# A change to a kernel

A Trainium2 kernel in raw Bass. Each change is traced through the code before it is run; then its result is given, and at the end why.

## The inputs

From the reference program:

~~~python
kernel_name = 'mk_macaron_d2_jaxref_r4_fb6e44'
~~~

The reference program's inputs, by name, type and shape:

~~~text
L0_attn_x: float32 [4, 1024, 256]
L0_attn_W_attn: float32 [768, 256]
L0_attn_W_proj: float32 [256, 256]
L0_ffn_kernel: float32 [256, 256]
L0_ffn_bias: float32 [256]
L0_ffn_a: float32 [256, 16]
L0_ffn_b: float32 [16, 256]
L1_attn_W_qkv: float32 [768, 256]
L1_attn_W_out: float32 [256, 256]
L1_attn_b_out: float32 [256]
L1_ffn_r1_w: float32 [128, 262]
L1_ffn_r1_b: float32 [128]
L1_ffn_r2_w: float32 [32, 128]
L1_ffn_w_up: float32 [32, 1024, 256]
L1_ffn_w_down: float32 [32, 256, 512]
L1_ffn_a_up: float32 [16, 256, 256]
L1_ffn_a_down: float32 [16, 256, 128]
~~~

## The kernel

This version passes the check below. Parts that the changes do not touch are left out, as marked.

~~~python
import collections
import itertools
from contextlib import ExitStack
import concourse.bass as bass
from concourse import mybir
ALU = mybir.AluOpType
ACT = mybir.ActivationFunctionType
F32 = mybir.dt.float32
BF16 = mybir.dt.bfloat16
I32 = mybir.dt.int32
AX_X = mybir.AxisListType.X
RMAX = bass.bass_isa.ReduceOp.max
P = 128
BATCH, SEQ, C = 4, 1024, 256
TOKENS = BATCH * SEQ
TILES = TOKENS // P
# ... lines 17 to 23 left out
class Stage:
    def __init__(self, nc, name):
        self.nc, self.name, self.ctx, self.sems = nc, name, ExitStack(), []
    def sb(self, name, shape, dt=F32):
        return self.ctx.enter_context(self.nc.sbuf_tensor(f"{self.name}_{name}", shape, dt))
    def sem(self, name):
        self.sems.append(self.nc.alloc_semaphore(name=f"{self.name}_{name}"))
        return self.sems[-1]
# ... lines 32 to 35 left out
class Chain:
    def __init__(self, eng, sem):
        self.eng, self.sem, self.base, self.n = eng, sem, 0, 0
    def link(self, ins):
        ins.then_inc(self.sem, 1)
        self.n += 1
        self.eng.wait_ge(self.sem, self.base + self.n)
    def enter(self, turn, per):
        self.outer, self.per = self.base + self.n, per
        self.base, self.n = turn * per + self.outer, 0
    def leave(self, turns):
        assert self.n == self.per, (self.n, self.per)
        self.base, self.n = self.outer + turns * self.per, 0
# ... lines 49 to 59 left out
    chain.link(nc.vector.scalar_tensor_tensor(out=tmp, in0=tmp, scalar=0.25, in1=tmp, op0=ALU.mult, op1=ALU.mult))
# ... lines 61 to 76 left out
def first_ffn(nc, s, o, w_dram, b_dram, a_dram, lora_b_dram, x_dram):
    st = Stage(nc, "ffn1")
    sb, sem = st.sb, st.sem
# ... lines 80 to 97 left out
    full, taken = banks.full, banks.taken
# ... lines 99 to 108 left out
    with nc.Block(no_gpsimd_drain=True) as block:
        @block.sync
        def _(sp):
# ... lines 112 to 116 left out
            for g in range(1, GROUPS):
                sp.dma_start(s.x[:, GT * g:GT * g + GT, :], x_view[g]).then_inc(x_in[g], 16)
                if g == 1:
                    sp.dma_start(bias_raw[:], b_dram.rearrange("(o c) -> o c", o=1).broadcast_to([P, C])).then_inc(bias_in, 16)
        @block.gpsimd
        def _(pool):
# ... lines 123 to 126 left out
            nc.gpsimd.affine_select(out=s.ident[:], in_=s.ident[:], compare_op=ALU.not_equal, fill=1.0,
                                    base=0, pattern=[[-1, P]], channel_multiplier=1).then_inc(ident_made, 1)
            chain.link(nc.gpsimd.memset(mask_f[:], 0.0))
            for level in range(7):
                n, size, at = 64 >> level, 4 << level, P - (P >> level)
                for half in range(2):
                    v = mask_f[:, half * P + at:half * P + at + n]
                    chain.link(nc.gpsimd.affine_select(out=v, in_=v, compare_op=ALU.is_ge, fill=MASKED,
                                                       base=half * P - size + 1, pattern=[[-size, n]],
                                                       channel_multiplier=1))
            for half in range(2):
                v = mask_f[:, half * P + P - 1:half * P + P]
                nc.gpsimd.affine_select(out=v, in_=v, compare_op=ALU.is_ge, fill=MASKED, base=half * P - 2 * P + 1,
                                        pattern=[[0, 1]], channel_multiplier=1).then_inc(mask_made, 1)
# ... lines 141 to 146 left out
            chain.link(nc.gpsimd.affine_select(out=o.tail_count[:, BT - 1:BT], in_=o.tail_count[:, BT - 1:BT],
                                               compare_op=ALU.is_ge, fill=2.0, base=P - 2, pattern=[[0, 1]],
                                               channel_multiplier=-1))
            chain.link(nc.gpsimd.affine_select(out=o.head_sum[:], in_=o.head_sum[:], compare_op=ALU.is_ge, fill=0.0,
                                               base=0, pattern=[[-HD, HEADS // CC]], channel_multiplier=1))
            chain.link(nc.gpsimd.affine_select(out=o.head_sum[:], in_=o.head_sum[:], compare_op=ALU.is_ge, fill=0.0,
                                               base=HD - 1, pattern=[[HD, HEADS // CC]], channel_multiplier=-1))
# ... lines 154 to 166 left out
            def bias(g):
# ... lines 168 to 170 left out
                nc.gpsimd.tensor_tensor(xg, xg, s.ffn_bias[:].rearrange("p (o c) -> p o c", o=1)
                                        .broadcast_to([P, GT, C]), ALU.add).then_inc(biased, 1)
# ... lines 173 to 184 left out
        def _(v):
# ... lines 186 to 214 left out
            nc.vector.tensor_copy(top_row[:], top[:].broadcast_to([1, P])).then_inc(top_made, 1)
# ... lines 216 to 258 left out
        def _(pe):
# ... lines 260 to 297 left out
        def _(act):
# ... lines 299 to 333 left out
HEADS, HD = 16, 16
QUAD = 4
# ... lines 336 to 347 left out
        self.bank, self.n, self.per = bank, n, per
# ... lines 349 to 352 left out
class Banks:
    def __init__(self, st):
        self.full = [st.sem(f"bank{b}_full") for b in range(8)]
        self.taken = [st.sem(f"bank{b}_taken") for b in range(8)]
        self.per = [0] * 8
    def start(self, eng):
        for count in self.full + self.taken:
            eng.sem_inc(count, 1)
# ... lines 361 to 371 left out
    sb = o.st.sb
# ... lines 373 to 387 left out
    at = (b * SC + j) * n
    return o.v_aug[:, at:at + n].rearrange("p (h d) -> p h d", d=HD + 1)
def load_quad(sp, o, n, k_hat, q_hat, landed):
    b, q = n // QUADS, n % QUADS
    rows = slice(q * QUAD * HD, (q + 1) * QUAD * HD)
    for i, part in enumerate(K_PARTS):
        sp.dma_start(k_hat[i * HD:(i + 1) * HD], o.k_parts[b, part, rows].rearrange("(h d) t -> d h t", d=HD)).then_inc(landed, 16)
    for i, part in enumerate(Q_PARTS):
        sp.dma_start(q_hat[i * HD:(i + 1) * HD], o.q_parts[b, part, rows].rearrange("(h d) t -> d h t", d=HD)).then_inc(landed, 16)
def attention_front(nc, s, o, wqkv_dram):
    st = Stage(nc, "attnf")
    sb, sem = st.sb, st.sem
# ... lines 400 to 413 left out
    full, taken = banks.full, banks.taken
    ring = iter(range(10 ** 6))
# ... lines 416 to 438 left out
        sem(n) for n in ("w_in", "dve", "pool_chain", "normed", "tails_made", "sets_made"))
# ... lines 440 to 443 left out
    with nc.Block(no_gpsimd_drain=True) as block:
        @block.sync
        def _(sp):
            banks.start(sp)
            sp.dma_start(w[:], wqkv_dram.rearrange("(k p) f -> p k f", p=P)).then_inc(w_in, 16)
            for b in range(BATCH):
# ... lines 450 to 457 left out
                last = u_vt[b, BT // 2 - 1]
# ... lines 459 to 470 left out
        def _(pool):
# ... lines 472 to 487 left out
        def _(v):
# ... lines 489 to 520 left out
            def split(b, x, uses, parts, out_sem, done):
# ... lines 522 to 526 left out
                nc.vector.tensor_copy(parts[:, 0], x).then_inc(done, 1)
                v.wait_ge(done, NPART * b + 1)
                chain.link(nc.vector.tensor_tensor(r, x, parts[:, 0], ALU.subtract))
                nc.vector.tensor_copy(parts[:, 1], r).then_inc(done, 1)
                v.wait_ge(done, NPART * b + 2)
                nc.vector.tensor_tensor(parts[:, 2], r, parts[:, 1], ALU.subtract).then_inc(done, 1)
                v.wait_ge(done, NPART * b + 3)
# ... lines 534 to 563 left out
        def _(pe):
# ... lines 565 to 620 left out
        def _(act):
# ... lines 622 to 659 left out
def attention_main(nc, s, o, wproj_dram, router_drams):
    st = Stage(nc, "attnm")
    sb, sem = st.sb, st.sem
# ... lines 663 to 675 left out
    on = tail_v
# ... lines 677 to 680 left out
    A_TILES = [(0, 1), (2, 3), (4,), (5,), (6,), (7,)]
# ... lines 682 to 684 left out
        at = {}
# ... lines 686 to 693 left out
        at = backs()
# ... lines 695 to 714 left out
    full, taken = banks.full, banks.taken
# ... lines 716 to 739 left out
        sem(n) for n in ("dve", "probs_used", "m_split", "tl_ready", "tail_exp", "weighted", "tailv_made", "on_made", "ones_made"))
# ... lines 741 to 744 left out
    with nc.Block(no_gpsimd_drain=True) as block:
        @block.sync
        def _(sp):
# ... lines 748 to 774 left out
        def _(pool):
# ... lines 776 to 793 left out
        def _(v):
            chain = Chain(v, dve)
            def highest(n, h, t):
                u, tiles = u_a[n, h, t], A_TILES[t]
# ... lines 798 to 823 left out
            def weigh(b):
                z = b % 2
                v.wait_ge(tail_exp, b + 1)
                nc.vector.tensor_tensor(tail_p[:, z], tail_p[:, z], o.tail_count[:].rearrange("p (t o) -> p t o", o=1)
                                        .broadcast_to([P, BT, HEADS]), ALU.mult).then_inc(weighted, 1)
# ... lines 829 to 870 left out
        def _(pe):
# ... lines 872 to 972 left out
        def _(act):
# ... lines 974 to 1024 left out
EXPERTS, INTER, GROUPS_A, A_INTER = 32, 512, 16, 128
CAP = int(1.25 * TOKENS / EXPERTS)
SLOTS = EXPERTS * CAP
SCALE_A = 0.05
HIDDEN = C // 2
STATS = 5
PAIRS = (INTER + A_INTER) // P
EQ = 4
ST_TILES = EQ * CAP // P
SLOT_TILES = SLOTS // P
ROW = C + 16
SPARE = ST_TILES * P
QUADS_E = EXPERTS // EQ
VALUES = 2
HALF = EXPERTS // 2
PARTS = P // HALF
PT = TILES // PARTS
COLS = PT * P
HIGH = [4 ** k for k in range(6, -1, -1)]
LOW = [4 ** k for k in range(7, -1, -1)]
ROUNDS = len(HIGH) + len(LOW)
FETCH = [(0, 4), (1, 2), (3,)]
TAIL = EQ
SIDE, HOTS = 4, 8
class RouterSetup:
    def __init__(self, st, s, drams):
        self.s, self.drams = s, drams
        self.loaded, self.pool_chain = st.sem("loaded"), st.sem("router_chain")
        self.mean_w = st.sb("mean_w", [P, HIDDEN])
        self.ints = st.sb("ints", [P, P], I32)
        self.mine = st.sb("mine", [P, P], F32)
    def load(self, sp):
        s, loaded, mean_w = self.s, self.loaded, self.mean_w
        r1_dram, r1s_dram, mean_dram, r1b_dram, r2_dram = self.drams
        sp.dma_start(s.r1[:], r1_dram.rearrange("(k p) h -> p k h", p=P)).then_inc(loaded, 16)
        sp.dma_start(s.r1s[:], r1s_dram).then_inc(loaded, 16)
        sp.dma_start(mean_w[:], mean_dram.rearrange("(o h) -> o h", o=1).broadcast_to([P, HIDDEN])).then_inc(loaded, 16)
        sp.dma_start(s.r1b[:], r1b_dram.rearrange("(h o) -> h o", o=1)).then_inc(loaded, 16)
        sp.dma_start(s.r2[:], r2_dram).then_inc(loaded, 16)
    def constants(self, nc, pool):
        s, ints, pool_chain = self.s, self.ints, self.pool_chain
        chain = Chain(pool, pool_chain)
        at = 0
        for out, pattern, base, step in ((s.e_down, [[-1, EXPERTS]], EXPERTS, 0),
                                         (s.tile_no, [[1, 2 * TILES]], 0, 0), (s.row_no, [[0, 1]], 1, 1)):
            n = pattern[0][1]
            chain.link(nc.gpsimd.iota(ints[:, at:at + n], pattern, base=base, channel_multiplier=step))
            chain.link(nc.gpsimd.tensor_copy(out[:], ints[:, at:at + n]))
            at += n
        chain.link(nc.gpsimd.iota(ints[:, at:at + ST_TILES], [[P, ST_TILES]], base=TOKENS + 1, channel_multiplier=1))
        chain.link(nc.gpsimd.tensor_copy(s.spare_no[:], ints[:, at:at + ST_TILES]))
        chain.link(nc.gpsimd.tensor_copy(self.mine[:, 0:HALF], s.ident[:, 0:HALF]))
        for j in range(1, PARTS):
            chain.link(nc.gpsimd.tensor_tensor(self.mine[:, 0:HALF], self.mine[:, 0:HALF], s.ident[:, HALF * j:HALF * (j + 1)], ALU.add))
        chain.link(nc.gpsimd.tensor_copy(s.same_e[:].rearrange("p (j e) -> p j e", e=HALF), self.mine[:, 0:HALF].rearrange(
            "p (o e) -> p o e", o=1).broadcast_to([P, PARTS, HALF])))
        chain.link(nc.gpsimd.tensor_copy(s.fold[:], s.ident[:, 0:VALUES * HALF]))
        for j in range(1, P // (VALUES * HALF)):
            chain.link(nc.gpsimd.tensor_tensor(s.fold[:], s.fold[:], s.ident[:, VALUES * HALF * j:VALUES * HALF * (j + 1)], ALU.add))
        chain.link(nc.gpsimd.iota(ints[:, 0:P], [[1, P]], base=1, channel_multiplier=0))
        chain.link(nc.gpsimd.tensor_copy(self.mine[:], ints[:, 0:P]))
# ... lines 1086 to 1091 left out
        chain.link(nc.gpsimd.iota(ints[:, at:at + 4], [[1, 4]], base=0, channel_multiplier=0))
        chain.link(nc.gpsimd.tensor_copy(s.tries_no[:], ints[:, at:at + 4]))
        chain.link(nc.gpsimd.memset(s.may_under[:, 0:1], float(CAP - TOKENS) / PARTS))
        chain.link(nc.gpsimd.memset(s.may_under[:, 1:2], float(2 * CAP - TOKENS - TOKENS // 2) / PARTS))
        chain.link(nc.gpsimd.memset(s.may_under[:, 2:3], float(2 * CAP - TOKENS) / PARTS))
        chain.link(nc.gpsimd.memset(s.limit[:, 0:1], float(TOKENS - CAP)))
        chain.link(nc.gpsimd.memset(s.limit[:, 1:3], float(TOKENS - 2 * CAP)))
    def fold_mean(self, nc, v):
        s, loaded, mean_w = self.s, self.loaded, self.mean_w
        v.wait_ge(loaded, 80)
# ... lines 1102 to 1104 left out
def alloc_moe(nc, s):
    sb = nc.alloc_sbuf_tensor
    s.r1 = sb("r1", [P, CC, HIDDEN], F32)
    s.r1s = sb("r1s", [STATS, HIDDEN], F32)
    s.r1b = sb("r1b", [HIDDEN, 1], F32)
    s.r2 = sb("r2", [HIDDEN, EXPERTS], F32)
    s.e_down = sb("e_down", [P, EXPERTS], F32)
    s.tile_no = sb("tile_no", [P, 2 * TILES], F32)
    s.row_no = sb("row_no", [P, 1], F32)
    s.spare_no = sb("spare_no", [P, ST_TILES], F32)
    s.same_e = sb("same_e", [P, P], F32)
    s.before_e = sb("before_e", [P, P], F32)
    s.same_b = sb("same_b", [P, P], BF16)
    s.twice_b = sb("twice_b", [P, P], BF16)
    s.half = sb("half", [P, TILES], F32)
    s.tiny = sb("tiny", [P, 1], F32)
    s.tries_no = sb("tries_no", [P, 4], F32)
    s.may_under = sb("may_under", [P, 3], F32)
    s.limit = sb("limit", [P, 3], F32)
    s.fold = sb("fold", [P, VALUES * HALF], F32)
    s.xn_rows = nc.dram_tensor("xn_rows", (TOKENS, ROW), F32, kind="Internal").ap()
    s.x_sum = nc.dram_tensor("x_sum", (TOKENS + SPARE, C), F32, kind="Internal").ap()
class Moe:
    def __init__(self, nc, s, name, up_dram, down_dram, aup_dram, adown_dram, out=None):
# ... lines 1129 to 1138 left out
        self.of_pick = st.sb("of_pick", [P, QUADS_E, ST_TILES, 2])
        self.gather_i = st.sb("gather_i", [P, SLOT_TILES], I32)
        self.scatter_i = st.sb("scatter_i", [P, QUADS_E * 2 * ST_TILES], I32)
        self.up_in, self.down_in = ([st.sem(f"{n}_in{k}") for k in range(EQ)] for n in ("up", "down"))
        self.a_up_in, self.a_down_in = ([st.sem(f"a_{n}_in{k}") for k in range(EQ // 2)] for n in ("up", "down"))
        self.x_kept = st.sem("x_kept")
        self.total = s.x_sum if out is None else out
    def make_choices(self, nc, s):
# ... lines 1147 to 1150 left out
        self.picked, self.numbered = st.sem("picked"), st.sem("numbered")
        self.choices = [Choice(nc, s, self, 0)]
        self.choices.append(Choice(nc, s, self, 1, self.choices[0]))
        self.xg = st.sb("xg", [P, 2, ST_TILES, ROW])
        self.x_in = [[st.sem(f"x_in{q}_{i}") for i in range(len(FETCH))] for q in range(2)]
        self.rows = s.xn_rows
    def gather(self, pool, quad):
        q = quad % 2
        for i, tiles in enumerate(FETCH):
            for k in tiles:
                at = quad * ST_TILES + k
                pool.indirect_dma_start(self.xg[:, q, k, :], None, self.rows,
                                        bass.IndirectOffsetOnAxis(ap=self.gather_i[:, at:at + 1], axis=0),
                                        bounds_check=TOKENS - 1, oob_is_err=True).then_inc(self.x_in[q][i], 16)
    def load_up(self, sp, e, k):
        sp.dma_start(self.w_up[k][:], self.drams[0][bass.ds(e, 1)].rearrange("o p c j -> (o p) c j")).then_inc(self.up_in[k], 16)
    def load_down(self, sp, e, k):
        sp.dma_start(self.w_down[k][:], self.drams[1][bass.ds(e, 1)].rearrange("o p c j -> (o p) c j")).then_inc(self.down_in[k], 16)
    def load_a_up(self, sp, g, k):
        sp.dma_start(self.a_up[k][:], self.drams[2][bass.ds(g, 1)].rearrange("o p c j -> (o p) c j")).then_inc(self.a_up_in[k], 16)
    def load_a_down(self, sp, g, k):
        sp.dma_start(self.a_down[k][:], self.drams[3][bass.ds(g, 1)].rearrange("o p j -> (o p) j")).then_inc(self.a_down_in[k], 16)
class Choice:
    def __init__(self, nc, s, m, half, earlier=None):
        self.nc, self.s, self.m, self.half = nc, s, m, half
        st, name = m.st, f"c{half}_"
        def sb(n, shape, dt=F32):
            return st.sb(name + n, shape, dt)
        self.score, self.above = sb("score", [P, COLS]), sb("above", [P, COLS])
        if earlier is None:
# ... lines 1181 to 1187 left out
        self.steps, self.level, self.quota, self.one = (sb(n, [P, 1]) for n in ("steps", "level", "quota", "one"))
        self.count, self.base = sb("count", [P, 2]), sb("base", [P, 2])
        self.pos = sb("pos", [P, 2, TILES], BF16)
        self.by_place = sb("by_place", [P, CAP])
        self.quads = QUADS_E // 2
        self.tiles = SLOT_TILES // 2
# ... lines 1194 to 1200 stand in the diff
            st.sem(name + n) for n in (
                "scored", "score_turned", "score_copied", "halved", "high_made", "low_made", "tried", "parted", "counted", "signed",
                "totaled", "tied", "offset", "placed", "place_turned", "pos_made", "valued", "hot_made", "slotted", "copied", "listed",
                "rows_known", "slots_made", "dve"))
        self.bank, self.score_bank = 4, 6 + half
    def of_half(self, rows):
        return rows[:, :, HALF * self.half:HALF * (self.half + 1)]
    def bind(self, v):
        self.chain = Chain(v, self.dve)
    def scores(self, v, missed, prob, groups=range(PT)):
        for g in groups:
            tiles = slice(g, TILES, PT)
            self.nc.vector.scalar_tensor_tensor(
                out=self.above[:, g * P:(g + 1) * P].rearrange("p (j e) -> p j e", e=HALF), in0=self.of_half(missed)[:, tiles],
                scalar=4.0, in1=self.of_half(prob)[:, tiles], op0=ALU.mult, op1=ALU.add).then_inc(self.scored, 1)
    def halves(self, v):
        nc = self.nc
        v.wait_ge(self.score_copied, 1)
        bits = self.score[:].bitcast(I32)
        nc.vector.memset(self.one[:], 1.0)
        nc.vector.tensor_scalar(self.n_above[:].bitcast(I32), bits, 16, None, ALU.arith_shift_right).then_inc(self.halved, 1)
        nc.vector.tensor_scalar(self.n_equal[:].bitcast(I32), bits, 0xFFFF, None, ALU.bitwise_and).then_inc(self.halved, 1)
# ... lines 1223 to 1246 left out
    def decide(self, v, k, split):
# ... lines 1248 to 1254 left out
        nc.vector.scalar_tensor_tensor(out=self.tries[:], in0=self.steps[:].broadcast_to([P, 4]), scalar=float((HIGH + LOW)[k]),
                                       in1=self.ahead[:], op0=ALU.mult, op1=ALU.add).then_inc(self.tried, 1)
    def ties(self, v):
# ... lines 1258 to 1260 left out
        nc.vector.tensor_scalar(self.above[:], self.score[:], self.level[:], None, ALU.is_gt, ALU.add, accum_out=self.count[:, 0:1])
        nc.vector.tensor_scalar(self.equal[:], self.score[:], self.level[:], None, ALU.is_equal, ALU.add,
                                accum_out=self.count[:, 1:2]).then_inc(self.tied, 1)
    def scan(self, v, i):
        nc, s = self.nc, self.s
        if i == 0:
            v.wait_ge(self.offset, 1)
            nc.vector.tensor_scalar(self.quota[:], s.ps[:, self.bank, 4:5], -1.0, float(CAP), ALU.mult, ALU.add)
            self.chain.link(nc.vector.tensor_copy(self.base[:], s.ps[:, self.bank, 6:8]))
        ones = self.one[:].broadcast_to([P, COLS])
        out, of = ((self.n_above, self.above), (self.n_equal, self.equal))[i]
        self.chain.link(nc.vector.tensor_tensor_scan(out[:], ones, of[:], self.base[:, i:i + 1], ALU.mult, ALU.add))
# ... lines 1273 to 1292 left out
    def hots(self, v, n):
# ... lines 1294 to 1297 left out
        self.nc.vector.tensor_tensor(
            self.m.hot[:, i, t // SIDE:(t + HOTS) // SIDE], self.m.place_no[:].rearrange("p (o n) q -> p o n q", o=1).broadcast_to(shape),
            self.pos[:, i, t:t + HOTS].rearrange("p (b o q) -> p b o q", o=1, q=SIDE).broadcast_to(shape),
            ALU.is_equal).then_inc(self.hot_made, 1)
    def lists(self, v):
        nc, s, m, chain = self.nc, self.s, self.m, self.chain
        of_pick = m.of_pick[:, self.quads * self.half:self.quads * (self.half + 1)]
        gather_i = m.gather_i[:, self.tiles * self.half:self.tiles * (self.half + 1)]
        scatter_i = m.scatter_i[:, 2 * self.tiles * self.half:2 * self.tiles * (self.half + 1)]
        held, token, added, spare = self.held, self.token, self.added, self.spare
        v.wait_ge(self.listed, 1)
        by_quad = held[:].rearrange("p n (q k) -> p n q k", k=ST_TILES)
# ... lines 1310 to 1316 left out
        of_quad = token[:].rearrange("p (q k) -> p q k", k=ST_TILES)
        first, second = of_pick[:, :, :, 0], of_pick[:, :, :, 1]
        chain.link(nc.vector.scalar_tensor_tensor(out=token[:], in0=held[:, 0], scalar=float(P), in1=held[:, 1],
                                                  op0=ALU.mult, op1=ALU.add))
        chain.link(nc.vector.tensor_scalar(second, of_quad, float(TOKENS), None, ALU.is_gt))
        chain.link(nc.vector.scalar_tensor_tensor(out=of_quad, in0=second, scalar=-float(TOKENS), in1=of_quad,
                                                  op0=ALU.mult, op1=ALU.add))
        nc.vector.tensor_scalar(gather_i, token[:], -1.0, 0.0, ALU.add, ALU.max).then_inc(self.rows_known, 1)
# ... lines 1325 to 1335 stand in the diff
            in1=spare_no, op0=ALU.is_equal, op1=ALU.mult))
        nc.vector.scalar_tensor_tensor(
            out=scatter_i, in0=added[:].rearrange("p q i k -> p (q i k)"), scalar=-1.0,
            in1=spare[:].rearrange("p q i k -> p (q i k)"), op0=ALU.add, op1=ALU.add).then_inc(self.slots_made, 1)
    def lows(self, pool):
        pool.wait_ge(self.halved, 2)
        self.nc.gpsimd.tensor_scalar(self.equal[:], self.n_equal[:].bitcast(I32), 0.5, None, ALU.add).then_inc(self.low_made, 1)
    def values(self, pool):
        nc, s, m = self.nc, self.s, self.m
        for i in range(2):
            mine, out = self.of_half(m.pick[i]), m.value[:, i, self.half]
            nc.gpsimd.tensor_tensor(out[:, :, 0:HALF], mine, s.tile_no[:, i * TILES:(i + 1) * TILES].rearrange(
                "p (t o) -> p t o", o=1).broadcast_to([P, TILES, HALF]), ALU.mult)
# ... lines 1349 to 1353 left out
    def highs(self, act):
        act.wait_ge(self.halved, 2)
        self.nc.scalar.activation(self.score[:], self.n_above[:].bitcast(I32), ACT.Copy, bias=0.5).then_inc(self.high_made, 1)
# ... lines 1357 to 1374 left out
    def total(self, pe, k, split):
# ... lines 1376 to 1394 left out
    def offsets(self, pe):
        nc, s = self.nc, self.s
        pe.wait_ge(self.tied, 1)
        nc.tensor.matmul(s.ps[:, self.bank, 4:5], s.same_e[:], self.count[:, 0:1], start=True, stop=True)
        nc.tensor.matmul(s.ps[:, self.bank, 6:8], s.before_e[:], self.count[:], start=True, stop=True).then_inc(self.offset, 1)
# ... lines 1400 to 1405 left out
    def table(self, pe, k):
        pe.wait_ge(self.pos_made, 2)
        pe.wait_ge(self.hot_made, k + 1)
        last = 2 * TILES - 1
        for n in range(k * HOTS, (k + 1) * HOTS):
            i, t = divmod(n, TILES)
            rows = slice(t % 4 * VALUES * HALF, (t % 4 + 1) * VALUES * HALF)
# ... lines 1413 to 1423 left out
class RouterFront:
    RING = 3
    def __init__(self, nc, st, s, m):
        self.nc, self.s, self.m = nc, s, m
        sb, sem = st.sb, st.sem
# ... lines 1429 to 1444 left out
        self.full, self.taken = banks.full, banks.taken
    def store(self, sp, g):
        sp.wait_ge(self.var_made, g + 1)
        sp.dma_start(self.total_view[g], self.s.x[:, GT * g:GT * g + GT, :]).then_inc(self.m.x_kept, 16)
        sp.wait_ge(self.normed, g + 1)
        sp.dma_start(self.rows_view[g], self.xn[:, g % self.RING]).then_inc(self.rows_out[g % self.RING], 16)
    def stored(self, sp):
# ... lines 1452 to 1485 left out
    def extremes(self, v, g):
# ... lines 1487 to 1489 left out
        rows = self.xn[:, g % self.RING]
# ... lines 1491 to 1507 left out
    def count(self, act, g, ks):
        act.wait_ge(self.near_made, g + 1)
        if g >= 3:
            act.wait_ge(self.full[self.u_s[g - 3].bank], self.u_s[g - 3].after(0))
        for k in ks:
            ins = self.nc.scalar.activation(self.size[:, g % 2, k, :], self.near[:, g % 2, k, :], ACT.Sign,
                                            accum_out=self.stat[:, g % 3, k, 4:5])
            if k == GT - 1:
                ins.then_inc(self.counted, 1)
# ... lines 1517 to 1559 left out
        for before in (self.u_x[g, 0], self.u_x[g, 1], self.u_s[g]):
# ... lines 1561 to 1577 left out
        elif what in ("turn_s", "hidden", "logits"):
            {"turn_s": self.u_s, "hidden": self.u_h, "logits": self.u_l}[what][g] = use()
class Picks:
    STEPS = 11
    def __init__(self, nc, s, m, chain, tiles):
        self.nc, self.s, self.m, self.chain, self.tiles = nc, s, m, chain, tiles
        self.key = m.key[:, tiles]
    def step(self, n, made=None):
        nc, m, tiles, key = self.nc, self.m, self.tiles, self.key
        prob, pick1, pick2 = (of[:, tiles] for of in (m.prob, *m.pick))
        many = tiles.stop - tiles.start
# ... lines 1589 to 1591 left out
        down = self.s.e_down[:].rearrange("p (o e) -> p o e", o=1).broadcast_to([P, many, EXPERTS])
# ... lines 1593 to 1618 left out
PICKED = slice(0, TILES - 2 * GT)
def ffn_router(nc, s, name, m):
# ... lines 1621 to 1625 left out
    sem = st.sem
# ... lines 1627 to 1629 left out
    full, taken = banks.full, banks.taken
# ... lines 1631 to 1636 left out
    u_t, u_m, ring = {}, {}, itertools.count()
# ... lines 1638 to 1644 left out
    with nc.Block(no_gpsimd_drain=True) as block:
        @block.sync
        def _(sp):
# ... lines 1648 to 1652 left out
        def _(pool):
            def bias(g):
                pool.wait_ge(normed, g + 1)
                xg = s.x[:, GT * g:GT * g + GT, :]
                nc.gpsimd.tensor_tensor(xg, xg, s.ffn_bias[:].rearrange("p (o c) -> p o c", o=1)
                                        .broadcast_to([P, GT, C]), ALU.add).then_inc(biased, 1)
# ... lines 1659 to 1671 left out
        def _(v):
# ... lines 1673 to 1700 left out
            for tiles, last in ((slice(0, 4 * GT), 3), (slice(4 * GT, PICKED.stop), GROUPS - 3)):
                picks = Picks(nc, s, m, chain, tiles)
                v.wait_ge(taken[r.u_l[last].bank], r.u_l[last].after(0))
# ... lines 1704 to 1706 left out
        def _(pe):
# ... lines 1708 to 1736 left out
        def _(act):
# ... lines 1738 to 1771 left out
def route(nc, s, st, m, room):
    sb, sem = st.sb, st.sem
    prob, (pick1, pick2) = m.prob, m.pick
    first, second = m.choices
    key, col, done, rest = m.key, m.col, PICKED, slice(PICKED.stop, TILES)
    share, ints = room[:, 0:TILES * (ROW - C)], room[:, TILES * (ROW - C):TILES * (ROW - C) + CAP].bitcast(I32)
# ... lines 1778 to 1780 left out
        sem(n) for n in ("dve", "exped", "zeroed", "shared", "shares_out", "cleared", "counted"))
    share_view = s.xn_rows[:, C:ROW].rearrange("(t p) i -> p t i", p=P)
    def sync(sp):
        for k in range(EQ):
            m.load_up(sp, k, k)
            if k == EQ - 1:
                sp.wait_ge(second.scored, PT)
# ... lines 1788 to 1796 left out
    def gpsimd(pool):
        nc.gpsimd.iota(ints[:], [[1, CAP]], base=1, channel_multiplier=0).then_inc(counted, 1)
# ... lines 1799 to 1809 left out
    def scalar(act):
        nc.scalar.activation(prob[:, done], key[:, done], ACT.Exp).then_inc(exped, 1)
# ... lines 1812 to 1833 left out
    def vector(v):
        chain = Chain(v, dve)
# ... lines 1836 to 1838 left out
        total, exp2, m1, m2 = (col[:, i, :] for i in (1, 3, 5, 6))
# ... lines 1840 to 1850 left out
        nc.vector.tensor_reduce(total[:, done], prob[:, done], AX_X, ALU.add)
        v.wait_ge(exped, 2)
        v.wait_ge(m.picked, 1)
        chain.link(nc.vector.tensor_reduce(total[:, rest], prob[:, rest], AX_X, ALU.add))
        chain.link(nc.vector.reciprocal(total, total))
# ... lines 1856 to 1858 left out
        def beside(k):
            if k == 3:
                missed(second)
            elif k == 4:
                shares(second)
            elif 5 <= k < 5 + PT:
                second.scores(v, key, prob, [k - 5])
            elif k == 9:
                v.wait_ge(exped, 3)
                nc.vector.tensor_scalar(m1, total, unit[:], None, ALU.mult)
                chain.link(nc.vector.tensor_tensor(m2, total, exp2, ALU.mult))
            elif k == 10:
                chain.link(nc.vector.tensor_tensor(total, m1, m2, ALU.add))
            elif k == 11:
                chain.link(nc.vector.reciprocal(total, total))
            elif k == 12:
                chain.link(nc.vector.tensor_scalar(total, total, 0.5, None, ALU.mult))
            elif k == 13:
                v.wait_ge(cleared, 1)
                nc.vector.tensor_tensor(share[:, :, 0], m1, total, ALU.mult)
                nc.vector.tensor_tensor(share[:, :, 1], m2, total, ALU.mult).then_inc(shared, 1)
# ... lines 1880 to 1897 left out
def experts(nc, s, st, m, y):
    sb, sem = st.sb, st.sem
    w_up, w_down, a_up, a_down = m.w_up, m.w_down, m.a_up, m.a_down
    up_in, down_in, a_up_in, a_down_in = m.up_in, m.down_in, m.a_up_in, m.a_down_in
    of_pick, scatter_i, total, x_kept, xg, x_in = m.of_pick, m.scatter_i, m.total, m.x_kept, m.xg, m.x_in
    QE = EQ * CAP
    TURNS = EXPERTS // (2 * EQ)
    picked = sb("picked", [P, 2, ST_TILES, 2])
    weight = sb("weight", [P, 2, ST_TILES])
    xgT = sb("xgT", [P, 2, CC, QE])
    gate = sb("gate", [P, PAIRS, CAP])
    HELD = [0, 1, 2, 3, 4, 0, 1, 2]
    h = sb("h", [P, EQ + 1, PAIRS, CAP])
    y_out = sem("y_out")
    y_free = [sem(f"y_free{q}") for q in range(2)]
    silu, chosen, weighed = sem("silu"), sem("chosen"), sem("weighed")
    banks = Banks(st)
    full, taken = banks.full, banks.taken
    ORDER = []
    for n in range(2 * EQ):
        if n == 0:
            ORDER += [("x", 0, 0)]
            for i in range(PAIRS):
# ... lines 1921 to 1927 stand in the diff
        if n % EQ == EQ - 1:
            ORDER += [("tails", n // EQ, None)]
        ORDER += [("down", n, None)]
    u_up, u_down, u_x, u_tails, ring, pairs = {}, {}, {}, {}, 0, 0
    for what, n, i in ORDER:
# ... lines 1933 to 1935 left out
        elif what == "down":
            u_down[n] = banks.use(5)
# ... lines 1938 to 1943 left out
    X_OF = [next(i for i, tiles in enumerate(FETCH) if k in tiles) for k in range(EQ)]
    late = m.choices[1]
# ... lines 1946 to 1950 left out
    def with_steps():
        orders, at = [], 0
        for t in range(TURNS // 2):
            order = []
            for what, n, i in ORDER:
                order.append((what, n, i))
                searching = at < len(STEPS) and STEPS[at][0] in ("halves", "decide")
                if what == "up" and i in (0, 3) or what == "down" and not searching:
# ... lines 1959 to 1965 left out
    def sync(sp):
        banks.start(sp)
        for q in range(2):
            sp.sem_inc(y_free[q], 1)
        def turn(t, last):
            def reached(u):
                value = u.after(t)
                return value if isinstance(t, int) else sp.to_reg(value)
            up = [reached(u_up[n, INTER // P - 1]) for n in range(2 * EQ)]
            a_up = [reached(u_up[n, PAIRS - 1]) for n in range(1, 2 * EQ, 2)]
            down = [reached(u_down[n]) for n in range(EQ - 1, 2 * EQ, EQ)]
            def next_up(n):
                if n < 2 * EQ and not (last and n >= EQ):
                    sp.wait_ge(full[u_up[n, INTER // P - 1].bank], up[n])
                    m.load_up(sp, t * 2 * EQ + n + EQ, n % EQ)
# ... lines 1981 to 1999 stand in the diff
            turn(t, False)
        turn(TURNS - 1, True)
    def gpsimd(pool):
        def gather(quad):
            q = quad % 2
            if quad >= 2:
                for i in range(len(FETCH)):
                    pool.wait_ge(taken[u_x[q, i].bank], u_x[q, i].after(quad // 2 - 1))
# ... lines 2008 to 2060 stand in the diff
            pe.wait_ge(x_in[q][i], 16 * len(tiles) * t + 16 * len(tiles))
            pe.wait_ge(taken[u.bank], u.before(t))
            for k, tile in enumerate(tiles):
                for c in range(CC):
                    at = (k * CC + c) * P
                    ins = nc.tensor.transpose(s.ps[:, u.bank, at:at + P], xg[:, q, tile, c * P:(c + 1) * P], s.ident[:])
# ... lines 2067 to 2088 left out
        def down(t, n):
            q, k, u = n // EQ, n % EQ, u_down[n]
# ... lines 2091 to 2098 left out
        def tails(t, q):
# ... lines 2100 to 2103 left out
            for i in range(PAIRS):
                last = u_up[EQ * q + EQ - 1, i]
                pe.wait_ge(taken[last.bank], last.after(t))
                for k in range(EQ):
                    rows = slice((CAP - P) * k, (CAP - P) * (k + 1))
                    ins = nc.tensor.matmul(s.ps[rows, u.bank, 0:C], h[:, HELD[EQ * q + k], i, P:CAP], down_weight(k, i),
                                           start=(i == 0), stop=(i == PAIRS - 1), skip_group_check=True)
            ins.then_inc(full[u.bank], 1)
        def choose(step, k):
            if step == "decide":
                late.total(pe, k, False)
            elif step == "scan" and k == 0:
                late.offsets(pe)
            elif step == "position" and k == 0:
                late.turn_places(pe)
            elif step == "hots" and k > 0:
                late.table(pe, k - 1)
# ... lines 2121 to 2140 left out
    def scalar(act):
# ... lines 2142 to 2145 left out
        def copy_x(t, q, i):
            u, tiles = u_x[q, i], FETCH[i]
# ... lines 2148 to 2156 left out
        def weigh(t, q, tile):
            u = u_tails[q] if tile == TAIL else u_down[EQ * q + tile]
            act.wait_ge(full[u.bank], u.after(t))
            if tile == 0:
                act.wait_ge(y_free[q], t + 1)
# ... lines 2162 to 2187 left out
    def vector(v):
        late.bind(v)
        def weights(t, q):
            for i, tiles in enumerate(FETCH):
                v.wait_ge(x_in[q][i], 16 * len(tiles) * t + 16 * len(tiles))
# ... lines 2193 to 2238 left out
def dispatch(nc, s, name, m):
# ... lines 2240 to 2242 left out
    with nc.Block(no_gpsimd_drain=True) as block:
        @block.sync
        def _(sp):
# ... lines 2246 to 2248 left out
        def _(pool):
# ... lines 2250 to 2252 left out
        def _(pe):
# ... lines 2254 to 2256 left out
        def _(act):
# ... lines 2258 to 2260 left out
        def _(v):
# ... lines 2262 to 2265 left out
def linear_router(nc, s, name, m, wqk_dram, wv_dram, wout_dram, bout_dram):
    st = Stage(nc, name)
    sb, sem = st.sb, st.sem
    RING = 4
# ... lines 2270 to 2284 left out
    full, taken = banks.full, banks.taken
    w_in, vo_in, var_made, rstd_made, dve, ones_made = (
        sem(n) for n in ("w_in", "vo_in", "var_made", "rstd_made", "dve", "ones_made"))
# ... lines 2288 to 2316 left out
    u_T, u_kv, u_acc, u_q, u_turn, u_kvw, u_out, ring = {}, {}, {}, {}, {}, {}, {}, itertools.count()
# ... lines 2318 to 2341 left out
    with nc.Block(no_gpsimd_drain=True) as block:
        @block.sync
        def _(sp):
            banks.start(sp)
            for g in range(GROUPS):
                sp.dma_start(s.x[:, GT * g:GT * g + GT, :], x_view[g]).then_inc(x_in[g], 16)
                if g == 1:
# ... lines 2349 to 2351 left out
                    sp.dma_start(bias[:], bout_dram.rearrange("(o c) -> o c", o=1).broadcast_to([P, C])).then_inc(w_in, 16)
# ... lines 2353 to 2356 left out
        def _(pool):
# ... lines 2358 to 2361 left out
            def add_bias(b):
                pool.wait_ge(normed, BG * b + BG)
                xb = s.x[:, b * BT:(b + 1) * BT, :]
                nc.gpsimd.tensor_tensor(xb, xb, bias[:].rearrange("p (o c) -> p o c", o=1)
                                        .broadcast_to([P, BT, C]), ALU.add).then_inc(biased, 1)
# ... lines 2367 to 2382 left out
        def _(v):
# ... lines 2384 to 2422 left out
            late = Picks(nc, s, m, chain, slice(4 * GT, PICKED.stop))
# ... lines 2424 to 2478 left out
        def _(pe):
# ... lines 2480 to 2507 left out
            def accumulate(b, k):
# ... lines 2509 to 2519 left out
                else:
                    pe.sem_inc(used, 1)
# ... lines 2522 to 2581 left out
        def _(act):
# ... lines 2583 to 2690 left out
~~~

## The check

Each version is built for the chip and then run in the instruction-level simulator with its race detector on. The run must end, and the outputs must be finite and agree with the reference within bounds. A version can fail by a data race, a semaphore race, a deadlock, NaN or inf, wrong values, a read of memory that it has not written, or a refusal by the build. The simulator fills memory that was never written with NaN and refuses most reads of bytes that still belong to an earlier tile.

## Change 1, to the kernel above

~~~diff
--- before.py
+++ after.py
@@ -1194,7 +1194,6 @@
         self.held = sb("held", [P, VALUES, self.tiles])
         self.token = sb("token", [P, self.tiles])
         self.added, self.spare = (sb(n, [P, self.quads, 2, ST_TILES]) for n in ("added", "spare"))
-        self.of_any, self.whole = sb("of_any", [P, self.quads, ST_TILES]), sb("whole", [P, self.quads, ST_TILES], I32)
         (self.scored, self.score_turned, self.score_copied, self.halved, self.high_made, self.low_made, self.tried, self.parted,
          self.counted, self.signed, self.totaled, self.tied, self.offset, self.placed, self.place_turned, self.pos_made,
          self.valued, self.hot_made, self.slotted, self.copied, self.listed, self.rows_known, self.slots_made, self.dve) = (
@@ -1325,11 +1324,6 @@
         nc.vector.tensor_scalar(first, second, -1.0, 1.0, ALU.mult, ALU.add)
         chain.link(nc.vector.tensor_tensor(added[:, :, 1], of_quad, second, ALU.mult))
         chain.link(nc.vector.tensor_tensor(added[:, :, 0], of_quad, added[:, :, 1], ALU.subtract))
-        spare_no = s.spare_no[:].rearrange("p (o k) -> p o k", o=1).broadcast_to([P, self.quads, ST_TILES])
-        chain.link(nc.vector.scalar_tensor_tensor(out=self.of_any[:], in0=of_quad, scalar=0.0, in1=spare_no,
-                                                  op0=ALU.is_equal, op1=ALU.mult))
-        nc.vector.scalar_tensor_tensor(out=self.whole[:], in0=of_quad, scalar=-1.0, in1=self.of_any[:],
-                                       op0=ALU.add, op1=ALU.add)
         spare_no = s.spare_no[:].rearrange("p (o k) -> p o k", o=1).broadcast_to([P, 2 * self.quads, ST_TILES])
         chain.link(nc.vector.scalar_tensor_tensor(
             out=spare[:].rearrange("p q i k -> p (q i) k"), in0=added[:].rearrange("p q i k -> p (q i) k"), scalar=0.0,
@@ -1921,7 +1915,7 @@
                 ORDER += [("up", 0, i)]
                 if i in (1, 3):
                     ORDER += [("x", 0, (i + 1) // 2)]
-        if n == 1:
+        if n == 2:
             ORDER += [("x", 1, i) for i in range(len(FETCH))]
         if n + 1 < 2 * EQ:
             ORDER += [("up", n + 1, i) for i in range(PAIRS)]
@@ -1981,19 +1975,19 @@
                     if n % 2:
                         sp.wait_ge(full[u_up[n, PAIRS - 1].bank], a_up[n // 2])
                         m.load_a_up(sp, t * EQ + n // 2 + EQ // 2, n % EQ // 2)
+            def next_down(q, k):
+                m.load_down(sp, t * 2 * EQ + EQ * q + k, k)
+                if k % 2 == 0:
+                    m.load_a_down(sp, t * EQ + q * EQ // 2 + k // 2, k // 2)
             for q in range(2):
-                if last and q == 1:
-                    break
-                first = 0 if q == 0 else EQ + 2
-                for n in range(first, EQ * q + EQ):
-                    next_up(n)
-                sp.wait_ge(full[u_down[EQ * q + EQ - 1].bank], down[q])
+                loaded = isinstance(t, int) and t == 0 and q == 0
                 for k in range(EQ):
-                    m.load_down(sp, t * 2 * EQ + EQ * q + EQ + k, k)
-                    if k % 2 == 0:
-                        m.load_a_down(sp, t * EQ + (q + 1) * EQ // 2 + k // 2, k // 2)
-                    if q == 0 and k % 2:
-                        next_up(EQ + k // 2)
+                    next_up(EQ * q + k)
+                    if k + 1 < EQ and not loaded:
+                        next_down(q, k + 1)
+                if not (last and q == 1):
+                    sp.wait_ge(full[u_down[EQ * q + EQ - 1].bank], down[q])
+                    next_down(q + 1, 0)
         for t in range(TURNS // 2):
             turn(t, False)
         with sp.Fori(TURNS // 2, TURNS - 1) as t:
@@ -2008,53 +2002,56 @@
                 pool.wait_ge(chosen, quad - 1)
             m.gather(pool, quad)
         stored = itertools.count(1)
-        def add(quad):
+        def store(quad, i, tiles):
             q, t = quad % 2, quad // 2
-            choice, at = m.choices[quad // late.quads], quad % late.quads
-            whole = [choice.whole[:, at, k:k + 1] for k in range(EQ)]
-            first, second = ([scatter_i[:, (quad * 2 + i) * ST_TILES + k:(quad * 2 + i) * ST_TILES + k + 1]
-                              for k in range(ST_TILES)] for i in range(2))
-            def store(k, rows):
+            for k in tiles:
                 u = u_tails[q] if k == TAIL else u_down[EQ * q + k]
+                at = (quad * 2 + i) * ST_TILES + k
                 pool.wait_ge(taken[u.bank], u.after(t))
-                nc.gpsimd.indirect_dma_start(total, bass.IndirectOffsetOnAxis(ap=rows, axis=0),
+                nc.gpsimd.indirect_dma_start(total, bass.IndirectOffsetOnAxis(ap=scatter_i[:, at:at + 1], axis=0),
                                              y[:, q, k, :], None, bounds_check=TOKENS + SPARE - 1, oob_is_err=True,
                                              compute_op=ALU.add).then_inc(y_out, 16)
-                return next(stored)
-            def landed(n):
-                if n > 0:
-                    pool.wait_ge(y_out, 16 * n)
-            done = add.done
-            landed(done)
-            if quad > 0:
-                pool.sem_inc(y_free[1 - q], 1)
-            if quad < QUADS_E - 1:
-                for rows in (first, second):
-                    for k in range(ST_TILES):
-                        done = store(k, rows[k])
-                    if rows is first:
-                        landed(done)
-            else:
-                for k in range(EQ - 1):
-                    done = store(k, whole[k])
-                    landed(done)
-                for rows in (first, second):
-                    for k in (TAIL, EQ - 1):
-                        done = store(k, rows[k])
-                    if rows is first:
-                        landed(done)
-            add.done = done
-        add.done = 0
+                done = next(stored)
+            return done
         gather(1)
         late.lows(pool)
         pool.wait_ge(x_kept, 16 * GROUPS)
-        for quad in range(QUADS_E):
+        gather(2)
+        done = 0
+        for quad in range(QUADS_E - 2):
+            one, other = (0, 1) if quad % 2 == 0 else (1, 0)
+            store(quad, one, range(EQ - 1))
+            if quad > 0:
+                pool.wait_ge(y_out, 16 * done)
+                pool.sem_inc(y_free[1 - quad % 2], 1)
+            done = store(quad, one, (TAIL, EQ - 1))
+            if quad == 0:
+                gather(3)
+            elif quad == QUADS_E // 2:
+                gather(quad + 2)
+            pool.wait_ge(y_out, 16 * done)
+            done = store(quad, other, range(ST_TILES))
             if quad + 2 == QUADS_E // 2:
                 pool.wait_ge(late.slots_made, 1)
-            if quad + 2 < QUADS_E:
                 gather(quad + 2)
-            add(quad)
-        pool.wait_ge(y_out, 16 * add.done)
+                gather(quad + 3)
+            elif quad == QUADS_E // 2:
+                gather(quad + 3)
+        a, b = QUADS_E - 2, QUADS_E - 1
+        done = store(a, 0, (0, 1))
+        pool.wait_ge(y_out, 16 * done)
+        pool.sem_inc(y_free[1], 1)
+        done = store(a, 1, (0, 1))
+        pool.wait_ge(y_out, 16 * done)
+        done = store(a, 0, (2, TAIL, 3))
+        pool.wait_ge(y_out, 16 * done)
+        store(a, 1, (2, TAIL, 3))
+        done = store(b, 1, (0, 1))
+        pool.wait_ge(y_out, 16 * done)
+        done = store(b, 0, (0, 1, 2, TAIL, 3))
+        pool.wait_ge(y_out, 16 * done)
+        done = store(b, 1, (2, TAIL, 3))
+        pool.wait_ge(y_out, 16 * done)
     def tensor(pe):
         def turn_x(t, q, i):
             u, tiles = u_x[q, i], FETCH[i]
~~~

### Trace

1. Hunks in order.
 - `of_any` and `whole` (SBUF, one pair per Choice) are no longer allocated.
 - The two vector instructions that filled them in `lists` go.
 - In `ORDER`, the three `("x", 1, i)` entries move from n == 1 to n == 2 (`xgT[:, 1]`, the `u_x` banks).
 - `sync`: `w_down`/`a_down` loads are spread along the quad (`next_down`), using `full`, `down_in` and `a_down_in`.
 - `gpsimd`: `add` becomes `store`. New scatter order, new gather places, new waits on `y_out`, new places for `y_free` increments, and the last quad no longer uses `whole`.

2. Removed buffers. Does anything printed still read `whole` or `of_any`? The reader of `whole` was `choice.whole[...]` in `add`, which is gone; `of_any` was read by the removed instruction that wrote `whole`. One removed instruction was linked on `dve`, but `Chain` counts links itself, and the write of `added[:, :, 0]` before it is linked: `chain.link(... added[:, :, 0] ...)`. The next `spare` instruction reads `added` after that link. `slots_made` still hangs on the last write of `scatter_i`. Closed.

3. `ORDER`. Up 4 is the first reader of `xgT[:, 1]` and is emitted at n = 3. The x entries at n = 2 precede up 3 and therefore up 4. The previous turn's readers (up 7 at its n = 6) are further back than before. The bank numbers given by the ring stand in left-out lines, but are derived from `ORDER`. No cycle is visible here.

4. `sync`, first trip. TURNS = 32 // 8 = 4: Python turns 0 and 1, `Fori(2, 3)`, then turn 3. At t = 0, q = 0, `loaded` is true, so only `next_up(0..3)` is issued; then comes the wait for down 3 and `next_down(1, 0)`: expert 4 into `w_down[0]`, group 2 into `a_down[0]`. At q = 1: `next_up(4)`, `next_down(1,1)` = expert 5, `next_up(5)`, expert 6 with group 3 into `a_down[1]`, `next_up(6)`, expert 7, `next_up(7)`, wait for down 7, `next_down(2,0)` = expert 8 with group 4. Each slot gets one load per quad, as the counts of `down_in` need.

5. Can a late down load deadlock? Down 5 needs `w_down[1]`, issued after up 4 is full. Up 4 is emitted at n = 3, before down 3. Down 6 needs up 5, emitted before down 4; down 7 needs up 6, emitted before down 5. Each wait looks at older PE work. In turn 3, `next_up(n)` is skipped for n >= 4 while `next_down(1, 1..3)` still loads experts 29 to 31, and the last wait is skipped. Is a slot overwritten while read? The loads of a quad follow the wait for `full[u_down[EQ * q + EQ - 1].bank]` of the preceding quad on the same sequencer. Its tails precede that down in `ORDER`, and the Trainium skill's TensorEngine page says matmuls complete in program order. Closed.

6. Gathers: 1 and 2 before the loop, 3 in quad 0, 4 and 5 after quad 2, 6 and 7 in quad 4. All are covered once here. Gathers 4 and 5 stand behind `pool.wait_ge(late.slots_made, 1)`. Gather 5 waits for quad 3's transposes in turn 1 (n = 2 of quad 2) and `chosen` 4; quad 3's rows come from gather 3. Gather 7 waits for quad 5's transposes in turn 2, fed by gather 5. No wait needs a later Pool instruction among the printed lines.

7. `y_free`. Semaphore 0 starts at 1 and rises at quads 1, 3, 5 to 4; quad 6 (t = 3) needs 4. Semaphore 1 starts at 1 and rises at quads 2, 4 and in the tail for a = 6 to 4; quad 7 needs 4. Before the increment at quad 1 Pool needs only downs 4 to 6, whose `weigh` waits for `y_free[1]` >= 1. No deadlock.

8. Scatter rows. A token must not be accumulated by two scatters in flight. Quad 0 issues first picks, waits, then second picks; quad 1 issues second picks, waits, then first picks; quad 2 begins with first picks. So the overlap across quads is always between picks of one kind, and a token has one expert per kind. Real rows are disjoint. Spare rows are not: `spare_no` depends only on k and the partition, so quad 0's second-kind tile 0 and quad 1's second-kind tile 0 can both name row TOKENS + p in `total`. The old code waited before reusing a tile's spare rows. The skill's DMA page says one accumulate can be lost beside another on the same bytes. No token row suffers, so values are unaffected, though this is an unordered DRAM access. Whether the detector resolves scattered rows is not shown.

9. `y_out` counts. Quad 0: 3 stores, then `done = store(quad, one, (TAIL, EQ - 1))` gives 5; `wait_ge(y_out, 80)` covers everything issued. Then five more: done = 10, 80 pending, no wait. Quad 1: `store(quad, one, range(EQ - 1))` issues stores 11, 12, 13 and drops their number, then `pool.wait_ge(y_out, 16 * done)` waits for 160. At that point up to 208 increments are outstanding or landed.

10. Can the wait for 160 be met by the wrong increments? Stores 6 to 10 and 11 to 13 all carry `.then_inc(y_out, 16)`. The DMA page says that issue order on one queue is not completion order, and that two DMAs in flight on one semaphore let a wait pass on the later one's engine increments. Does a wait on another semaphore save it? Before store 11 stands only `pool.wait_ge(taken[u.bank], u.after(t))`, which speaks of ScalarE evacuating PSUM, not of stores 6 to 10. Nothing else orders them.

11. What the wait guards: `pool.sem_inc(y_free[1 - quad % 2], 1)`, which lets `act.wait_ge(y_free[q], t + 1)` pass so that turn 1 overwrites `y[:, 0]`. If an increment of store 11 stands in for one of store 10, `y[:, 0, 4, :]` may still be read. The pattern repeats at quads 2 to 5: at quad 2, done = 20 and stores 21 to 23 are in flight; at quad 5, done = 50 and stores 51 to 53. The old `add` called `landed(done)` before issuing anything new, and the gathers use one semaphore per FETCH group, so their partial waits never share one.

12. Tail. After `store(a, 0, (0, 1))` done = 62 covers all issued; every later wait also follows the latest numbered store. `store(a, 1, (2, TAIL, 3))` and `store(b, 1, (0, 1))` share one wait, whose count includes both. Total 80 stores, final wait 1280. The tail is sound in its counts. Quad a's first and second picks are separated by waits, and b's second-kind stores beside a's second-kind ones are disjoint in tile.

13. Weighing. Loads, gathers and `y_free` close. The remaining fault is the partial wait on `y_out`, present from quad 1 on every run: increments from stores 11 to 13 can satisfy a wait meant for stores 6 to 10. The spare-row overlap is a second candidate, dependent on how the detector treats indirect accumulates. A detector that takes one Pool queue as completing in order would pass the first, so some chance of a pass stays. The forecast is a semaphore race at the `y_out` wait in quad 1.

Verdict before the run: it fails with a semaphore race (chance of passing: 36 in 100).

### Result

The version failed with a data race.

~~~text
RaceCondition: Single-core race (core 0)
READ(x_sum) without proper synchronization with prior op WRITE(x_sum) that updates moe1e_y_out to 96, but this READ only waited on moe1e_y_out >= 80. Both are SDMA packets (numbered per (queue, engine) ring, over the whole run, in the order their producers registered them): prior is packet #25 on SWDGE queue 0 (qPoolDynamic) engine 0; current is packet #30 on SWDGE queue 0 (qPoolDynamic) engine 0: same ring (engine 0), but no packet from #25 up to (not including) #30 carries DMB, and a bit on the later packet itself orders nothing before it. Remedy: DMB on the earlier packet (or one between th [cut]
Prior Instruction I-10305 :  PL DMACopy out=[dt.float32@x_sum_set:[[256, 4736], [1, 256]]] in=[dt.float32@moe1e_y_set:[[2560, 128], [1, 256]], dt.int32@moe1_scatter_i_set+5:[[80, 128], [1, 1]], R[Pool_val_4735_10303]] queue=qPoolDynamic mode=Copy oob_is_err=True cce_op=AluOpType.add single_packet=False ant_dge_precooked=False  update:S[moe1e_y_out]+=16
Current Instruction I-10325 :  PL DMACopy out=[dt.float32@x_sum_set:[[256, 4736], [1, 256]]] in=[dt.float32@moe1e_y_set+1280:[[2560, 128], [1, 256]], dt.int32@moe1_scatter_i_set+15:[[80, 128], [1, 1]], R[Pool_val_4735_10323]] queue=qPoolDynamic mode=Copy oob_is_err=True cce_op=AluOpType.add single_packet=False ant_dge_precooked=False  update:S[moe1e_y_out]+=16
~~~

## Trying a fix

Step 8's spare-row overlap: `scatter_i` offsets 5 and 15 are tile 0, second kind, of quads 0 and 1, stores 6 (`y_out` 96) and 11. Landing stores before the next quad cures this and step 10's wait; the tail's quad 6 after quad 5 has the same slip. The message is cut.

~~~diff
--- before.py
+++ after.py
@@ -2021,8 +2021,8 @@
         for quad in range(QUADS_E - 2):
             one, other = (0, 1) if quad % 2 == 0 else (1, 0)
-            store(quad, one, range(EQ - 1))
             if quad > 0:
                 pool.wait_ge(y_out, 16 * done)
                 pool.sem_inc(y_free[1 - quad % 2], 1)
+            store(quad, one, range(EQ - 1))
             done = store(quad, one, (TAIL, EQ - 1))
             if quad == 0:
@@ -2039,7 +2039,8 @@
                 gather(quad + 3)
         a, b = QUADS_E - 2, QUADS_E - 1
+        pool.wait_ge(y_out, 16 * done)
+        pool.sem_inc(y_free[1], 1)
         done = store(a, 0, (0, 1))
         pool.wait_ge(y_out, 16 * done)
-        pool.sem_inc(y_free[1], 1)
         done = store(a, 1, (0, 1))
         pool.wait_ge(y_out, 16 * done)
~~~

Each quad now waits until every earlier store has landed, so spare rows of one tile are never in flight twice and each `y_out` wait counts all that was issued. The tail's later pairs use different tiles of one kind. `y_free` rises as often as before, after the same reads, and the moved waits need only issued DMAs. The risk left is a hidden second fault in the new down loads, the gathers or the `ORDER` move, whose bank lines are not printed. Chance of passing: 77 in 100.

The patched version passed the check.

The pass bears out the spare-row cause for the named pair; the patched version was not run on a chip. The message names `x_sum` and no row; that the shared rows are spare ones follows from step 8's reading of `scatter_i`. The patch adds more order than needed: between neighbouring quads, token rows of one kind are disjoint, and so are spare rows of different tiles, yet their overlap goes, except in the tail. "Each quad now waits until every earlier store has landed" is false of quad 7: stores 71 and 72 follow stores 68 to 70 unwaited. The tail's moved wait was not tested alone.

## Why change 1 failed

The Trainium skill's DMA page has the rule: an accumulate beside another on the same bytes can lose an addition, so wait for the earlier DMA's semaphore. Before the change, `landed(done)` at the head of `add` was that wait. On a chip that loss likely falls only in spare rows, which stand for no token, so the reported pair is likely harmless there; not run.

The trace in hindsight. Step 8 found the exact pair, "quad 0's second-kind tile 0 and quad 1's second-kind tile 0", then set it aside with "Whether the detector resolves scattered rows is not shown". The check lists a data race as a failure in its own right, apart from wrong values.

Step 13 ranked it second. Step 9 already had the order: stores 11 to 13 are issued before `pool.wait_ge(y_out, 16 * done)`, so the collision is met before the partial wait. Step 13 also left room for a detector that takes one Pool queue as completing in order; the message denies that for one ring.

Step 12 looked at the tail's counts and kinds but not at its first stores: `store(a, 0, (0, 1))` followed quad 5's first-kind stores with no wait, on the same two tiles' spare rows.

The partial wait of steps 10 and 11 is real: the increments of stores 11 to 13 come neither after that wait nor after the increments it counts, and could free `y[:, 0]` early on a chip (not run). Whether this checker would report it is not shown. The patched version lacks it, because the wait comes before store 11.

To carry over. When a change lets accumulating scatters of neighbouring blocks overlap, check the dummy rows as strictly as the real ones. Among the faults found, rank first the one whose instruction is issued before the other's wait.
